# A change to a kernel

A Trainium2 kernel in raw Bass. Each change is traced through the code before it is run; then its result is given, and at the end why.

## The inputs

From the reference program:

~~~python
kernel_name = 'mk_decoder_preln_d1_seqx_r8_b0f0e4'
~~~

The reference program's inputs, by name, type and shape:

~~~text
x: float32 [64, 64, 128]
ctx_1024: float32 [64, 64, 128]
L0_attn_Wv: float32 [128, 128]
L0_attn_bv: float32 [128]
L0_attn_Wo: float32 [128, 128]
L0_attn_bo: float32 [128]
L0_ffn_router_w: float32 [7, 128]
L0_ffn_routing_bias: float32 [7]
L0_ffn_sw1: float32 [352, 128]
L0_ffn_sw2: float32 [128, 352]
L0_ffn_sw3: float32 [352, 128]
L0_ffn_ew1: float32 [7, 352, 128]
L0_ffn_ew2: float32 [7, 128, 352]
L0_ffn_ew3: float32 [7, 352, 128]
~~~

## The kernel

This version passes the check below. Parts that the changes do not touch are left out, as marked.

~~~python
from contextlib import ExitStack
import concourse.bass as bass
from concourse import mybir
P = 128
D = 128
S = 64
B = 64
H = 16
DK = D // H
NB = P // S
U = B // NB
G = 2
HG = H // G
HP = H // 2
E = 7
NE = E + 1
I = 352
NTOK = B * S
CH = 3
LAST = I - (CH - 1) * P
SLOTS = (NTOK + E * (P - 1)) // P
NROW = 4
HALF = D + 2
ROW = 2 * HALF
WT, TOK = D, D + 1
LATE = 25
EARLY = 4
SPLIT = 8
PATCHED = 4
RING = 8
CHUNK = 4
VW = 2 * 2 * DK
K_DIRECT = RING // CHUNK
NOWHERE = 1.0e6
EPS = 1e-5
KNEE = 8.0
Q_KNEE = 1.0 + 2.718281828459045 ** -KNEE
F32 = mybir.dt.float32
I32 = mybir.dt.int32
ALU = mybir.AluOpType
ACT = mybir.ActivationFunctionType
AX = mybir.AxisListType
def build(nc, x, ctxk, ctxv, wv, bv, wo, bo, rw, rb, wup, wdn, ident, hmask, tri, small, tokens, out):
    ctx = ExitStack()
    with ctx:
        def sb(name, shape, dt=F32):
            return ctx.enter_context(nc.sbuf_tensor(name, shape, dt))
        sems = {}
        def sem(name):
            if name not in sems:
                sems[name] = ctx.enter_context(nc.semaphore(name))
            return sems[name]
# ... lines 53 to 59 left out
        x_all = rows_all[:, :, HALF:HALF + D]
# ... lines 61 to 65 left out
        wup_sb = sb("wup_sb", [P, NE, 2 * I])
        wdn_sb = sb("wdn_sb", [P, NE, CH, D])
# ... lines 68 to 80 left out
        tri_sb = sb("tri_sb", [P, 2, P])
# ... lines 82 to 86 left out
        nowhere_row = sb("nowhere_row", [P, ROW])
# ... lines 88 to 95 left out
        NORM = {"s": 0, "p": 1, "x": 2}
# ... lines 97 to 110 left out
        psum = ctx.enter_context(nc.psum_tensor("psum", [P, 8, 512], F32))
        bank = [psum[:, i, :] for i in range(8)]
# ... lines 113 to 136 left out
        e1 = {n: sb(f"e1_{n}", [P, E]) for n in ("n", "tiles", "ctiles")}
        se_cmp = sb("se_cmp", [P, SLOTS, E])
        se_f = sb("se_f", [P, SLOTS])
        slot_expert = sb("slot_expert", [P, SLOTS], I32)
        ps_pre, ps_tot = bank[4][:, 0:E * U], bank[4][:, E * U:2 * E * U]
        load = lambda eng, dst, src, name: eng.dma_start(dst, src).then_inc(sem(name), 16)
        sums_of = lambda v, h2: v[S * h2:S * (h2 + 1), :].rearrange("p (a s e) -> p a s e", s=2, e=2 * DK)[
            :, :, 1, DK * h2:DK * (h2 + 1)]
        def at(unit):
            return unit + 1
        def steps(eng, body, n, head, tail, turn=2):
            for t in range(head):
                body(t, t % turn)
            with eng.Fori(0, (n - head - tail) // turn) as i:
                for k in range(turn):
                    body(i * turn + (head + k), (head + k) % turn)
            for t in range(n - tail, n):
                body(t, t % turn)
        LAG = {"norm": 0, "xT": 0, "proj": 1, "S_s": 1, "soft_s": 2, "out": 3, "xb": 3, "q": 4, "pv_x": 5, "on_x": 6, "st_x": 7}
        LAST_LAG = max(LAG.values())
        px_turn = lambda t: t + 1
        HT_BATCHES = [range(4 * n, 4 * n + 4) for n in range(7)] + [range(28, 30), range(30, 31), range(31, 32)]
        FIRST_HT = 33
        LAST_FULL = U + LAG["soft_s"]
        def phase_a(body, first=0, last=U + LAST_LAG):
            for t in range(first, last):
                u = {k: t - d for k, d in LAG.items()}
                body(t, u, lambda k: 0 <= u[k] < U)
        def wait_apart(eng, *waits):
            waits = [(name, value if isinstance(value, int) else eng.snap(eng.to_reg(value))) for name, value in waits]
            eng.wait_ge(sem("ready"), 1)
            for name, value in waits:
                eng.wait_ge(sem(name), value)
        def expert_of(s, engine):
            return nc.values_load_multi_w_load_instructions(
                slot_expert[0:1, s:s + 1] if isinstance(s, int) else slot_expert[0:1, bass.ds(s, 1)],
                engines=[engine], min_val=0, max_val=E - 1,
                skip_runtime_bounds_check_because="a count of 0/1 comparisons, clamped to E - 1 by DVE")[1][0]
        def early_unit(u):
            return isinstance(u, int) and u < 2
        def first_unit(u):
            return isinstance(u, int) and u < 1
        block = ctx.enter_context(nc.Block())
        o_dram = nc.dram_tensor("attention_out", (U, NB, H, S, DK), F32, kind="Internal").ap()
        o_rows = o_dram.rearrange("u b h q d -> (u b h q d)").rearrange("(u p c) -> u p c", p=P, c=D)
        hs_dram = nc.dram_tensor("sorted_rows", (SLOTS * P, ROW), F32, kind="Internal").ap()
        hs_halves = hs_dram.rearrange("r (k c) -> (r k) c", k=2)
        hs_tiles = hs_dram.rearrange("(s p) c -> p s c", p=P)
        kpack = nc.dram_tensor("cross_keys", (S, U, NB, D), F32, kind="Internal").ap()
        xv = x.rearrange("(u p) d -> p u d", p=P)
        @block.sync
        def _(sp):
# ... lines 189 to 198 left out
            def cross_keys(c, heads):
                units = slice(CHUNK * c, CHUNK * (c + 1))
                place = slice(CHUNK * (c % 2), CHUNK * (c % 2 + 1))
                for g in range(G):
                    for h in heads:
                        rows = slice(S * g + DK * h, S * g + DK * (h + 1))
                        if c >= K_DIRECT:
                            load(sp, kx[rows, place, :, h, :].rearrange("p u b k -> p (u b) k"),
                                 kpack[DK * h:DK * (h + 1), units, :, S * g:S * (g + 1)].rearrange("p u b k -> p (u b) k"),
                                 f"l_kx{c % 2}")
                            continue
                        for b in range(NB):
                            load(sp, kx[rows, place, b, h, :], ctxk[S * b + DK * h:S * b + DK * (h + 1), units, S * g:S * (g + 1)],
                                 f"l_kx{c % 2}")
            def cross_values(u):
                if u >= RING:
                    sp.wait_ge(sem("x_pv"), G * (u - RING + 1))
                for h2 in range(2):
                    rows = slice(S * h2, S * (h2 + 1))
                    load(sp, vx[rows, u % RING, :].rearrange("p (a e) -> p a e", e=VW)[:, :, DK * h2:DK * (h2 + 1)],
                         ctxv[rows, u, :].rearrange("p (a d) -> p a d", d=DK), f"l_vx{u % RING}")
            def keys(c, q, half):
                if c < 2 and q == 0 and half == 0:
                    sp.wait_ge(sem(f"kx_zero{c}"), 1)
                if c >= 2 and q == 0 and half == 0:
                    sp.wait_ge(sem("x_sc"), CHUNK * (c - 1))
                    sp.wait_ge(sem(f"k_packed{c // 2}"), 16 * NB)
                cross_keys(c, (2 * q + half,))
            def body(t, u, live):
                if live("out"):
                    sp.wait_ge(sem("s_on"), at(u["out"]))
                    for b in range(NB):
                        load(sp, o_dram[u["out"], b, :, :, :].rearrange("h q d -> q h d"),
                             on["s"][S * b:S * (b + 1), :, :, :].rearrange("p a c d -> p (a c) d"), "s_out")
                if 0 <= t - 2 < U:
                    if t == 2:
                        sp.wait_ge(sem("vx_ready"), 2)
                    cross_values(t - 2)
                if live("out"):
                    sp.wait_ge(sem("s_out"), 16 * NB * at(u["out"]))
                    if u["out"] >= 2:
                        sp.wait_ge(sem("s_oT"), at(u["out"]) - 2)
                    load(sp, orow[u["out"] % 2][:], o_rows[u["out"], :, :], f"w_rows{u['out'] % 2}")
                if t < U:
                    keys(t // CHUNK, t % CHUNK, 0)
                    keys(t // CHUNK, t % CHUNK, 1)
                for tile in prefill_of_step(t):
                    load(sp, hs_tiles[:, tile, :], nowhere_row[:, :], "prefilled")
                if t == U - 6:
                    load(sp, rb_sb[:], rb.partition_broadcast(P), "l_router")
                if t == U - 5:
                    load(sp, small_sb[:], small.partition_broadcast(P), "l_router")
                if t == U - 3:
                    load(sp, tok_sb[:], tokens, "l_router")
                if t == U - 2:
                    load(sp, tri_sb[:], tri, "l_router")
            def prefill_of_step(t):
                first, last = [min(max(s - 3, 0), U - 3) + min(max(s - 14, 0), SLOTS - U + 3) for s in (t, t + 1)]
                return range(first, last)
            sp.wait_ge(sem("nowhere"), 3)
            phase_a(body)
            sp.wait_ge(sem("b_sent"), 16 * LATE)
            sp.wait_ge(sem("h_sent"), 16 * (U - LATE))
            for s in range(SPLIT):
                if s >= 2:
                    sp.wait_ge(sem(f"c_row{s % 2}"), 16 * (s // 2))
                load(sp, hs_all[:, s, 0:HALF], hs_tiles[:, s, 0:HALF], f"c_row{s % 2}")
            sp.wait_ge(sem("x_sent"), 16 * (U - LATE))
# ... lines 267 to 275 left out
        N_FIRST, N_SECOND, N_ROUTER = 16 * 4, 16 * 3, 16 * 4
        V_UNIT = 16 * 2
        N_WEIGHT = 9
        def keys_landed(c):
            return sum(16 * H * (1 if d >= K_DIRECT else NB) for d in range(c % 2, c + 1, 2))
        @block.gpsimd
        def _(pool):
            nc.gpsimd.memset(mhalf[:], -0.5).then_inc(sem("ready"), 1)
            nc.gpsimd.memset(zero[:], 0.0).then_inc(sem("zeroed"), 1)
            for i in range(2):
                nc.gpsimd.memset(mv[i][:], 1.0).then_inc(sem("mv_set"), 1)
            nc.gpsimd.memset(nowhere_row[:, 0:TOK], 0.0).then_inc(sem("nowhere"), 1)
            nc.gpsimd.memset(nowhere_row[:, HALF:ROW], 0.0).then_inc(sem("nowhere"), 1)
            nc.gpsimd.memset(nowhere_row[:, TOK:HALF], NOWHERE).then_inc(sem("nowhere"), 1)
            nc.gpsimd.memset(et["pad"][:], 0.0).then_inc(sem("pad_zero"), 1)
            nc.gpsimd.memset(rows_all[:, :, HALF + D:ROW], 0.0).then_inc(sem("row_ends"), 1)
            pool.wait_ge(sem("row_ends"), 1)
            for i in range(2):
# ... lines 294 to 300 left out
            def normed(k, t, u, dst, free):
                i = t % 2
                if free is not None and u >= 1:
                    pool.wait_ge(sem(free), u)
                nc.gpsimd.tensor_scalar(dst, x_all[:, u, :], nmean[i][:, NORM[k]:NORM[k] + 1], rs[i][:, NORM[k]:NORM[k] + 1],
                                        ALU.add, ALU.mult).then_inc(sem(f"{k}_xn"), 1)
            def body(t, u, live):
# ... lines 308 to 326 left out
                if live("xb"):
                    if u["xb"] == 0:
                        pool.wait_ge(sem("obias"), 1)
                    pool.wait_ge(sem("p_xn"), at(u["xb"]))
                    nc.gpsimd.tensor_tensor(x_all[:, u["xb"], :], x_all[:, u["xb"], :], obias[:], ALU.add).then_inc(sem("p_xb"), 1)
                if live("q"):
                    pool.wait_ge(sem("s_mv"), at(u["q"]))
# ... lines 334 to 343 left out
                if live("proj"):
# ... lines 345 to 347 left out
                    nc.gpsimd.tensor_tensor(
                        k_s[:], pT[:].rearrange("p (b k) -> p b k", b=NB).unsqueeze(2).broadcast_to([P, NB, HG, S]),
                        hmask_sb[:, 0:HG].unsqueeze(1).unsqueeze(3).broadcast_to([P, NB, HG, S]), ALU.mult).then_inc(sem("s_khd"), 1)
                if live("norm") or live("st_x"):
                    pool.wait_ge(sem("px_rs"), px_turn(t))
# ... lines 353 to 364 left out
                if live("st_x"):
                    normed("x", t, u["st_x"], h_all[:, u["st_x"], :], None)
                if t == 2:
                    nc.gpsimd.memset(wdn_sb[0:P - LAST, :, CH - 1, :], 0.0).then_inc(sem("overlap_zero"), 1)
                    pool.wait_ge(sem("overlap_zero"), 1)
            phase_a(body)
            pool.wait_ge(sem("prefilled"), 16 * SLOTS)
            for n in range(EARLY):
                g = gT[n % 2][:].rearrange("p c q -> p (c q)")
                pool.wait_ge(sem("f_act"), at(n))
                pool.wait_ge(sem("up_out"), at(n))
                nc.gpsimd.tensor_tensor(g, g, early_up[n % 2], ALU.mult).then_inc(sem("early_g"), 1)
            pool.wait_ge(sem("x_xn"), U)
            pool.wait_ge(sem("weight_steps"), N_WEIGHT)
            pool.wait_ge(sem("placed"), 3)
            def scatter(table, where, n, rows, name):
                pool.indirect_dma_start(
                    out=table, out_offset=bass.IndirectOffsetOnAxis(ap=where[:, n:n + 1], axis=0),
                    in_=rows, in_offset=None).then_inc(sem(name), 16)
            def pause(k):
                if k >= 1:
                    pool.wait_ge(sem("paused"), k)
                nc.gpsimd.memset(rest, 0.0).then_inc(sem("paused"), 1)
# ... lines 388 to 397 left out
            def put_rows(p):
                pool.indirect_dma_start(
                    out=out, out_offset=bass.IndirectOffsetOnAxis(ap=token[p][:, 0:1], axis=0),
                    in_=yrow[p][:, :], in_offset=None,
                    bounds_check=NTOK - 1, oob_is_err=False).then_inc(sem(f"c_put{p}"), 16)
            def put(s, p):
                wait_apart(pool, ("f_y", at(s + U)))
                put_rows(p)
            for s in range(PATCHED):
                pool.wait_ge(sem("f_y"), at(s + U))
                pool.wait_ge(sem(f"c_x{s}"), 16)
                nc.gpsimd.tensor_tensor(yrow[s][:], yrow[s][:], hs_all[:, s, HALF:HALF + D], ALU.add).then_inc(sem("patched"), 1)
                pool.wait_ge(sem("patched"), s + 1)
                put_rows(s)
# ... lines 412 to 419 left out
        def _(pe):
            def keep_clock(n, into):
                for _ in range(n):
                    nc.tensor.matmul(into[:, 0:2 * P], nowhere_row[:, 0:P], nowhere_row[:, 0:2 * P], start=True, stop=True)
# ... lines 424 to 427 left out
            def scores(k, u, q, keys):
                if u >= 1:
                    pe.wait_ge(sem(f"{k}_prT"), G * u)
                for g, b in ((0, 0), (1, 1), (0, 1), (1, 0)):
                    last = nc.tensor.matmul(ps_s[k][g][S * b:S * (b + 1), :], q[S * g:S * (g + 1), S * b:S * (b + 1)],
                                            keys[S * g:S * (g + 1), b, :, :].rearrange("p h k -> p (h k)"),
                                            start=True, stop=True)
                last.then_inc(sem(f"{k}_sc"), 1)
            def turn(k, u, g):
                pe.wait_ge(sem(f"{k}_exp"), G * u + g + 1)
                for i in range(4):
                    last = nc.tensor.transpose(ps_s[k][g][:, i * P:(i + 1) * P],
                                               pr[k][:, g, 2 * i:2 * i + 2, :].rearrange("p h k -> p (h k)"), id_sb[:])
                last.then_inc(sem(f"{k}_turn"), 1)
            def weigh(k, u, g, values):
                pe.wait_ge(sem(f"{k}_prT"), G * u + g + 1)
                if g == 0 and u >= 1:
                    pe.wait_ge(sem(f"{k}_on"), u)
                for b in range(NB):
                    for i in range(4):
                        pair = NB * (4 * g + i) + b
                        last = nc.tensor.matmul(ps_wT[k][VW * i:VW * (i + 1), g, S * b:S * (b + 1)],
                                                values[:, VW * pair:VW * (pair + 1)],
                                                prT[k][:, g, i, S * b:S * (b + 1)], start=True, stop=True,
                                                tile_position=(0, VW * i))
                last.then_inc(sem(f"{k}_pv"), 1)
            def turn_back(k, u):
                pe.wait_ge(sem(f"{k}_oe"), at(u))
                for g in range(G):
                    last = nc.tensor.transpose(ps_w[k][:, P * g:P * (g + 1)], oT[k][:, g, :], id_sb[:])
                last.then_inc(sem(f"{k}_ot"), 1)
            def turn_rows(n):
                if n >= 2:
                    pe.wait_ge(sem("r_hTall"), n - 1)
                pe.wait_ge(sem("x_xn"), HT_BATCHES[n][-1] + 1)
                for k, unit in enumerate(HT_BATCHES[n]):
                    last = nc.tensor.transpose(bank[n % 2][:, P * k:P * (k + 1)], h_all[:, unit, :], id_sb[:])
                last.then_inc(sem("r_hT"), 1)
            def route(n):
                pe.wait_ge(sem("r_hTall"), n + 1)
                for unit in HT_BATCHES[n]:
                    nc.tensor.matmul(ps_r[:, unit, :], hT_all[:, unit, :], rw_sb[:], start=True, stop=True).then_inc(sem("r_r"), 1)
            def query(u):
                pe.wait_ge(sem("s_xn"), at(u))
                nc.tensor.transpose(ps_qT, xn["s"][:], id_sb[:]).then_inc(sem("s_qT"), 1)
            def cross_scores(u):
                if u % CHUNK == 0:
                    pe.wait_ge(sem(f"l_kx{u // CHUNK % 2}"), keys_landed(u // CHUNK))
                pe.wait_ge(sem("x_q"), at(u))
                scores("x", u, qT, kx[:, u % RING, :, :, :])
            def cross_weighed(u):
                pe.wait_ge(sem(f"l_vx{u % RING}"), V_UNIT * (u // RING + 1))
                weigh("x", u, 0, vx[:, u % RING, :])
                weigh("x", u, 1, vx[:, u % RING, :])
            def turn_output(u):
                pe.wait_ge(sem(f"w_rows{u % 2}"), 16 * (u // 2 + 1))
                if u == 0:
                    pe.wait_ge(sem("obias"), 1)
                if u >= 1:
                    pe.wait_ge(sem("x_q"), u)
                nc.tensor.transpose(ps_oT, orow[u % 2][:], id_sb[:]).then_inc(sem("s_oT"), 1)
            def project(u):
                pe.wait_ge(sem("s_onT"), at(u))
                nc.tensor.matmul(ps_wo, onT[:], wo_sb[:], start=True, stop=True).then_inc(sem("s_wo"), 1)
            def body(t, u, live):
                if live("q"):
                    query(u["q"])
                if live("proj"):
                    pe.wait_ge(sem("p_xnT"), at(u["proj"]))
                    for b in range(NB):
                        for j in range(4):
                            h2, k = j // 2, S * b + VW * (j % 2)
                            last = nc.tensor.matmul(
                                ps_v[VW * j:VW * (j + 1), S * b:S * (b + 1)], xnT[:, k:k + VW],
                                wv_sb[:].rearrange("p (a c d) -> p c a d", a=HP, c=2)[:, h2, :, :], start=True, stop=True,
                                tile_position=(0, VW * j))
                    last.then_inc(sem("p_pv"), 1)
                    for j in range(4):
                        rows = slice(VW * j, VW * (j + 1))
                        last = nc.tensor.matmul(ps_pT[rows, :], wv_sb[:, rows], xnT[:], start=True, stop=True, tile_position=(0, VW * j))
                    last.then_inc(sem("p_p"), 1)
                if t in (2, 3):
                    keep_clock(4, bank[3])
                if live("on_x"):
                    turn_back("x", u["on_x"])
                if live("q"):
                    cross_scores(u["q"])
                if live("soft_s"):
                    turn("s", u["soft_s"], 0)
# ... lines 517 to 550 left out
                    pe.wait_ge(sem("l_second"), N_SECOND)
                    pe.wait_ge(sem("bvrows"), 1)
                    nc.tensor.matmul(ps_bias, bvrows_sb[:], wo_sb[:], start=True, stop=True).then_inc(sem("bias"), 1)
            phase_a(body, last=LAST_FULL)
            query(U - 2)
            turn_back("x", U - 4)
            cross_scores(U - 2)
            cross_weighed(U - 3)
            route(0)
            turn_rows(2)
            turn_output(U - 1)
            project(U - 1)
            turn("x", U - 2, 0)
            turn("x", U - 2, 1)
            turn_rows(3)
            query(U - 1)
            turn_back("x", U - 3)
            cross_scores(U - 1)
            cross_weighed(U - 2)
            route(1)
            turn_rows(4)
            route(2)
            turn("x", U - 1, 0)
            turn("x", U - 1, 1)
            turn_back("x", U - 2)
            route(3)
            cross_weighed(U - 1)
            turn_rows(5)
            turn_back("x", U - 1)
            route(4)
            turn_rows(6)
            route(5)
            turn_rows(7)
            route(6)
            turn_rows(8)
            route(7)
            turn_rows(9)
            route(8)
            route(9)
            pe.wait_ge(sem("l_w"), 16 * (2 * NE + 4 * CH))
            pe.wait_ge(sem("overlap_zero"), 1)
            pe.wait_ge(sem("r_hTall"), len(HT_BATCHES))
            def up(n, p, weights, tokens):
                for ps, first, done in ((ps_gate, 0, "f_gate"), (ps_up, I, "f_up")):
                    for c in range(CH):
                        start = first + min(c * P, I - P)
                        last = nc.tensor.matmul(ps[p][:, c * P:(c + 1) * P], weights[:, start:start + P], tokens,
                                                start=True, stop=True)
                    last.then_inc(sem(done), 1)
            def down(n, p, expert):
                if isinstance(n, int) and n < EARLY:
                    pe.wait_ge(sem("early_g"), at(n))
                else:
                    pe.wait_ge(sem("f_g"), at(n) - EARLY)
                if isinstance(n, int) and 2 <= n < EARLY + 2:
                    pe.wait_ge(sem("y_out"), at(n) - 2)
                elif not early_unit(n):
                    pe.wait_ge(sem("f_y"), at(n) - 2)
                for c in range(CH):
                    last = nc.tensor.matmul(ps_y[p], gT[p][:, c, :], wdn_sb[:, expert, c, :], start=(c == 0), stop=(c == CH - 1))
                last.then_inc(sem("f_down"), 1)
            def shared_up(n, p):
                up(n, p, wup_sb[:, E, :], hT_all[:, n, :])
            def shared(n, p):
                down(n, p, E)
                shared_up(n + 2, p)
            def early_bank(n):
                pe.wait_ge(sem("f_act"), at(n) - 2)
                pe.wait_ge(sem("up_out"), at(n) - 2)
# ... lines 620 to 622 left out
            shared_up(2, 0)
            pe.wait_ge(sem("l_router"), N_ROUTER)
            pe.wait_ge(sem("chosen"), 1)
            by_et = rt["oh"][:].rearrange("p u e -> p e u")
            nc.tensor.matmul(ps_pre, tri_sb[:, 0, :], by_et, start=True, stop=True)
            nc.tensor.matmul(ps_tot, tri_sb[:, 1, :], by_et, start=True, stop=True).then_inc(sem("counted"), 1)
            for n in range(EARLY):
                down(n, n % 2, E)
# ... lines 631 to 640 left out
            def to_hT(s, p):
                pe.wait_ge(sem("c_fx"), at(s))
                if not early_unit(s):
                    pe.wait_ge(sem("f_hT"), at(s) - 2)
                nc.tensor.transpose(ps_fhT[p], fx[p][:], id_sb[:]).then_inc(sem("c_hT"), 1)
            def routed_up(s, p):
                pe.wait_ge(sem("c_w"), at(s))
                pe.wait_ge(sem("f_hT"), at(s))
                up(s + U, p, wtile[p][:], fhT[p][:])
            def routed(s, p):
                tail = isinstance(s, int)
                down(s + U, p, expert_of(s, mybir.EngineType.PE))
                if not (tail and s + 3 >= SLOTS):
                    to_hT(s + 3, 1 - p)
                if not (tail and s + 2 >= SLOTS):
                    routed_up(s + 2, p)
            pe.wait_ge(sem("experts"), 1)
            to_hT(0, 0)
            to_hT(1, 1)
            down(U - 2, 0, E)
            routed_up(0, 0)
            down(U - 1, 1, E)
            to_hT(2, 0)
            routed_up(1, 1)
            steps(pe, routed, SLOTS, 2, 4)
        @block.scalar
        def _(act):
            act.wait_ge(sem("zeroed"), 1)
            vx_all, kx_second = ring[:, RING * NB * HG * S:], kx[:, CHUNK:RING, :, :, :].rearrange("p u b h k -> p (u b h k)")
            nc.scalar.copy(vx_all, zero[:, 0:1].broadcast_to([P, RING * 4 * P])).then_inc(sem("vx_zero"), 1)
            act.wait_ge(sem("ready"), 1)
            nc.scalar.activation(warm[:], mhalf[:, 0:1], ACT.Exp)
            act.wait_ge(sem("v_ones"), 4)
            def exp(k, t, u, g):
                act.wait_ge(sem(f"{k}_sub"), G * u + g + 1)
                if k == "x":
                    act.wait_ge(sem("s_rs"), at(u))
                nc.scalar.activation(pr[k][:, g, :, :], pr[k][:, g, :, :], ACT.Exp,
                                     scale=rs[t % 2][:, 0:1] if k == "x" else float(DK) ** -0.5).then_inc(sem(f"{k}_exp"), 1)
            def turned(k, u, g):
                act.wait_ge(sem(f"{k}_turn"), G * u + g + 1)
                if u >= 1:
                    act.wait_ge(sem(f"{k}_pv"), G * (u - 1) + g + 1)
                nc.scalar.copy(prT[k][:, g, :, :].rearrange("p i q -> p (i q)"), ps_s[k][g]).then_inc(sem(f"{k}_prT"), 1)
            def evicted(k, u):
                act.wait_ge(sem(f"{k}_pv"), G * at(u))
                if u >= 1:
                    act.wait_ge(sem(f"{k}_ot"), u)
                nc.scalar.copy(oT[k][:], ps_wT[k]).then_inc(sem(f"{k}_oe"), 1)
            def bulk_of_step(t):
                if t in (2, 6, 10, 14, 18, 22):
                    load(act, x_all[:, t + 6:t + 10, :], xv[:, t + 6:t + 10, :], f"l_x{t + 6}")
                if t in (3, 4, 7, 8, 11, 12):
                    c, b = t // 4 + 1 - (t % 4 == 0), (t + 1) % 4
                    units = slice(RING * c, RING * (c + 1))
                    load(act, kpack[:, units, b, :], ctxk[S * b:S * (b + 1), units, :], f"k_packed{c}")
                if 9 <= t < 9 + 2 * NE:
                    e, half = (t - 9) // 2, slice(I * ((t - 9) % 2), I * ((t - 9) % 2 + 1))
                    load(act, wup_sb[:, e, half], wup[:, e, half], "l_w")
                if 19 <= t < 19 + 4 * CH:
                    c, experts = (t - 19) // 4, slice(2 * ((t - 19) % 4), 2 * ((t - 19) % 4 + 1))
                    rows = slice(0 if c < CH - 1 else P - LAST, P)
                    load(act, wdn_sb[rows, experts, c, :], wdn[experts, c * P:min((c + 1) * P, I), :].rearrange("e i c -> i e c"), "l_w")
            def turned_rows(n):
                act.wait_ge(sem("r_hT"), n + 1)
                units = HT_BATCHES[n]
                nc.scalar.copy(hT_all[:, units[0]:units[-1] + 1, :].rearrange("p u d -> p (u d)"),
                               bank[n % 2][:, 0:P * len(units)]).then_inc(sem("r_hTall"), 1)
            def query(u):
                act.wait_ge(sem("s_qT"), at(u))
                if u >= 1:
                    act.wait_ge(sem("x_sc"), u)
                nc.scalar.copy(qT[:], ps_qT).then_inc(sem("x_q"), 1)
            def output(u):
                act.wait_ge(sem("s_oT"), at(u))
                if u >= 1:
                    act.wait_ge(sem("s_wo"), u)
                nc.scalar.copy(onT[:], ps_oT).then_inc(sem("s_onT"), 1)
            def body(t, u, live):
                if live("pv_x"):
                    turned("x", u["pv_x"], 0)
                    turned("x", u["pv_x"], 1)
                if live("q"):
                    query(u["q"])
                if live("proj"):
                    act.wait_ge(sem("p_p"), at(u["proj"]))
                    act.wait_ge(sem("p_pv"), at(u["proj"]))
                    if u["proj"] >= 1:
                        act.wait_ge(sem("s_khd"), u["proj"])
                        act.wait_ge(sem("s_sc"), u["proj"])
                    nc.scalar.activation(pT[:], ps_pT, ACT.Identity, bias=bv_sb[:, 0:1]).then_inc(sem("p_pT"), 1)
                if live("soft_s"):
                    exp("s", t, u["soft_s"], 0)
                    exp("s", t, u["soft_s"], 1)
                if live("proj"):
                    if u["proj"] >= 2:
                        act.wait_ge(sem("s_pv"), G * (u["proj"] - 1))
                    for h2 in range(2):
                        rows = slice(S * h2, S * (h2 + 1))
                        last = nc.scalar.copy(v_s[u["proj"] % 2][rows, :].rearrange("p (a b e) -> p b a e", a=HP, b=NB)[:, :, :, DK * h2:DK * (h2 + 1)],
                                              ps_v[rows, :].rearrange("p (b a d) -> p b a d", a=HP, b=NB))
                    last.then_inc(sem("p_v"), 1)
                if live("soft_s"):
                    turned("s", u["soft_s"], 0)
                    turned("s", u["soft_s"], 1)
                bulk_of_step(t)
                if live("pv_x"):
                    evicted("x", u["pv_x"])
                if live("soft_s"):
                    evicted("s", u["soft_s"])
                if live("out"):
                    output(u["out"])
                if live("q"):
                    exp("x", t, u["q"], 0)
                if live("xT"):
                    act.wait_ge(sem("p_xT"), at(u["xT"]))
                    if u["xT"] >= 1:
                        act.wait_ge(sem("p_p"), u["xT"])
                        act.wait_ge(sem("p_pv"), u["xT"])
                    nc.scalar.copy(xnT[:], ps_xT).then_inc(sem("p_xnT"), 1)
                if t == 1:
                    act.wait_ge(sem("vx_zero"), 1)
                    for h2 in range(2):
                        ones = sums_of(vx[:, :, :].rearrange("p u c -> p (u c)"), h2)
                        nc.scalar.activation(ones, zero[S * h2:S * (h2 + 1), 0:1].unsqueeze(2).broadcast_to(list(ones.shape)),
                                             ACT.Exp).then_inc(sem("vx_ready"), 1)
                if t == 2:
                    nc.scalar.copy(kx_second, zero[:, 0:1].broadcast_to([P, CHUNK * NB * HG * S])).then_inc(sem("kx_zero1"), 1)
                if live("q"):
                    exp("x", t, u["q"], 1)
# ... lines 771 to 786 left out
            evicted("x", U - 2)
            turned_rows(4)
            exp("x", step[U - 1], U - 1, 0)
            exp("x", step[U - 1], U - 1, 1)
            turned("x", U - 1, 0)
            turned("x", U - 1, 1)
            turned_rows(5)
            evicted("x", U - 1)
            for n in range(6, len(HT_BATCHES)):
                turned_rows(n)
            def silu(n, p):
                act.wait_ge(sem("f_gate"), at(n))
                if not early_unit(n):
                    act.wait_ge(sem("f_down"), at(n) - 2)
                nc.scalar.activation(gT[p][:].rearrange("p c q -> p (c q)"), ps_gate[p][:, 0:CH * P],
                                     ACT.Silu).then_inc(sem("f_act"), 1)
            act.wait_ge(sem("clipped"), 1)
            nc.scalar.activation(rt["q"][:], rt["cl"][:], ACT.Exp, scale=-1.0).then_inc(sem("exped"), 1)
            def up_out(n, p):
                act.wait_ge(sem("f_up"), at(n))
                if n >= 2:
                    act.wait_ge(sem("early_g"), at(n) - 2)
                nc.scalar.copy(early_up[p], ps_up[p][:, 0:CH * P]).then_inc(sem("up_out"), 1)
            def y_out(n, p):
                act.wait_ge(sem("f_down"), at(n))
                nc.scalar.copy(early_y[n], ps_y[p]).then_inc(sem("y_out"), 1)
# ... lines 813 to 823 left out
            def tile_weights(s, p):
                if not early_unit(s):
                    act.wait_ge(sem("f_up"), at(s + U) - 2)
                nc.scalar.copy(wtile[p][:], wup_sb[:, expert_of(s, mybir.EngineType.Activation), :]).then_inc(sem("c_w"), 1)
            def routed_hT(s, p):
                act.wait_ge(sem("c_hT"), at(s))
                if not early_unit(s):
                    act.wait_ge(sem("f_up"), at(s + U) - 2)
                nc.scalar.copy(fhT[p][:], ps_fhT[p]).then_inc(sem("f_hT"), 1)
            def routed(s, p):
                if not (isinstance(s, int) and s + 1 >= SLOTS):
                    silu(s + (U + 1), 1 - p)
                if not (isinstance(s, int) and s + 3 >= SLOTS):
                    routed_hT(s + 3, 1 - p)
                    tile_weights(s + 3, 1 - p)
            act.wait_ge(sem("experts"), 1)
            tile_weights(0, 0)
            silu(U - 2, 0)
            tile_weights(1, 1)
            silu(U - 1, 1)
            routed_hT(0, 0)
            routed_hT(1, 1)
            silu(U, 0)
# ... lines 847 to 850 left out
        def _(dve):
            done = [0]
            def link(ins):
                done[0] += 1
                ins.then_inc(sem("chain"), 1)
                dve.wait_ge(sem("chain"), done[0])
            def moments(k, u):
                if u >= 1:
                    dve.wait_ge(sem(f"{k}_mv"), u)
                nc.vector.bn_stats(st[k][:], x_all[:, u, :]).then_inc(sem(f"{k}_st"), 1)
            def mean_variance(k, t, u):
                dve.wait_ge(sem(f"{k}_st"), at(u))
                dve.wait_ge(sem("mv_set"), 2)
                if k == "s" and u >= 2:
                    dve.wait_ge(sem("s_ve"), u - 1)
                    dve.wait_ge(sem("s_xn"), u - 1)
                if k != "s" and t >= 2:
                    dve.wait_ge(sem("px_ve"), px_turn(t - 2))
                    dve.wait_ge(sem("px_mean"), px_turn(t - 2))
                nc.vector.bn_aggr(mv[t % 2][:, NORM[k], :], st[k][:]).then_inc(sem(f"{k}_mv"), 1)
            def scores_of(k, g):
                return ps_s[k][g].rearrange("p (h k) -> p h k", h=HG)
            both = lambda k: (psum[:, 0:2, :] if k == "s" else psum[:, 2:4, :]).rearrange("p g (h k) -> p g h k", h=HG)
            def maxima(k, u):
                dve.wait_ge(sem(f"{k}_sc"), at(u))
                nc.vector.tensor_reduce(mx[k][:], both(k), AX.X, ALU.max).then_inc(sem(f"{k}_mx"), G)
            def soften_both(k, u):
                dve.wait_ge(sem(f"{k}_mx"), G * at(u))
                if u >= 1:
                    dve.wait_ge(sem(f"{k}_turn"), G * u)
                nc.vector.tensor_tensor(pr[k][:], both(k), mx[k][:].unsqueeze(3).broadcast_to([P, G, HG, S]),
                                        ALU.subtract).then_inc(sem(f"{k}_sub"), G)
            def soften(k, u, g):
                dve.wait_ge(sem(f"{k}_mx"), G * u + g + 1)
                if u >= 1:
                    dve.wait_ge(sem(f"{k}_turn"), G * (u - 1) + g + 1)
                nc.vector.tensor_tensor(pr[k][:, g, :, :], scores_of(k, g), mx[k][:, g, :].unsqueeze(2).broadcast_to([P, HG, S]),
                                        ALU.subtract).then_inc(sem(f"{k}_sub"), 1)
            weighed = lambda k: ps_w[k].rearrange("p (a s c d) -> p a s c d", a=HP, s=2, c=2)
            def invert(k, u):
                dve.wait_ge(sem(f"{k}_ot"), at(u))
                nc.vector.reciprocal(rden[k][:], weighed(k)[:, :, 1, :, 0]).then_inc(sem(f"{k}_rden"), 1)
            def normalise(k, u):
                dve.wait_ge(sem(f"{k}_rden"), at(u))
                if k == "s" and u >= 1:
                    dve.wait_ge(sem("s_out"), 16 * NB * u)
                if k == "x" and u >= 1:
                    dve.wait_ge(sem("x_x"), u)
                nc.vector.tensor_tensor(on[k][:], weighed(k)[:, :, 0, :, :], rden[k][:].unsqueeze(3).broadcast_to([P, HP, 2, DK]),
                                        ALU.mult).then_inc(sem(f"{k}_on"), 1)
            X_LOADS = {0: "l_x0", 2: "l_x1", 8: "l_x8", 12: "l_x12", 16: "l_x16", 20: "l_x20", 24: "l_x24", 28: "l_x28"}
            def body(t, u, live):
                if live("st_x"):
                    dve.wait_ge(sem("x_x"), at(u["st_x"]))
                    moments("x", u["st_x"])
                if live("norm"):
                    if u["norm"] in X_LOADS:
                        dve.wait_ge(sem(X_LOADS[u["norm"]]), 16)
                    moments("p", u["norm"])
                if live("out"):
                    invert("s", u["out"])
                    normalise("s", u["out"])
                if live("q"):
                    dve.wait_ge(sem("p_xb"), at(u["q"]))
                    dve.wait_ge(sem("s_wo"), at(u["q"]))
                    nc.vector.tensor_tensor(x_all[:, u["q"], :], ps_wo, x_all[:, u["q"], :], ALU.add).then_inc(sem("s_x"), 1)
                if live("st_x"):
                    mean_variance("x", t, u["st_x"])
                if live("q"):
                    dve.wait_ge(sem("s_x"), at(u["q"]))
                    moments("s", u["q"])
                if live("norm"):
                    mean_variance("p", t, u["norm"])
                if live("q"):
                    mean_variance("s", t, u["q"])
                if live("soft_s"):
                    maxima("s", u["soft_s"])
                    soften("s", u["soft_s"], 0)
                    soften("s", u["soft_s"], 1)
                if live("on_x"):
                    invert("x", u["on_x"])
                    normalise("x", u["on_x"])
                if live("q"):
                    maxima("x", u["q"])
                    soften_both("x", u["q"])
                if t == 1:
                    nc.vector.memset(kx[:, 0:CHUNK, :, :, :], 0.0).then_inc(sem("kx_zero0"), 1)
                    dve.wait_ge(sem("l_first"), N_FIRST)
                    dve.wait_ge(sem("l_bv"), 16)
                    link(nc.vector.tensor_reduce(dmask[:], id_sb[:].rearrange("p (h d) -> p d h", d=DK), AX.X, ALU.add))
                    link(nc.vector.tensor_tensor(bvall_sb[:].rearrange("p (h d) -> p h d", d=DK),
                                                 bvall_sb[:].rearrange("p (h d) -> p h d", d=DK),
                                                 dmask[:, :].unsqueeze(1).broadcast_to([P, H, DK]), ALU.mult))
                    link(nc.vector.tensor_reduce(bvh[:], bvall_sb[:].rearrange("p (h d) -> p h d", d=DK), AX.X, ALU.add))
                    nc.vector.tensor_copy(bvrows_sb[:].rearrange("p (b h r) -> p b h r", b=NB, h=H),
                                          bvh[:, :].unsqueeze(1).unsqueeze(3).broadcast_to([P, NB, H, S // H])).then_inc(sem("bvrows"), 1)
                if t == 2:
                    dve.wait_ge(sem("l_second"), N_SECOND)
                    dve.wait_ge(sem("bias"), 1)
                    nc.vector.tensor_tensor(obias[:], ps_bias, bo_sb[:], ALU.add).then_inc(sem("obias"), 1)
            phase_a(body)
            def gated(n, p):
                dve.wait_ge(sem("f_act"), at(n))
                dve.wait_ge(sem("f_up"), at(n))
                g = gT[p][:].rearrange("p c q -> p (c q)")
                nc.vector.tensor_tensor(g, g, ps_up[p][:, 0:CH * P], ALU.mult).then_inc(sem("f_g"), 1)
            def shared_row(n, p):
                early = isinstance(n, int) and n < EARLY
                dve.wait_ge(sem("y_out" if early else "f_down"), at(n))
                nc.vector.scalar_tensor_tensor(
                    x_all[:, n, :], early_y[n] if early else ps_y[p], r1["c1"][:, n:n + 1] if isinstance(n, int) else r1["c1"][:, bass.ds(n, 1)],
                    x_all[:, n, :], ALU.mult, ALU.add).then_inc(sem("f_y"), 1)
            def b_step(n, k):
                gated(n + 1, (k + 1) % 2)
                if not first_unit(n):
                    shared_row(n - 1, (k - 1) % 2)
# ... lines 967 to 969 left out
            dve.wait_ge(sem("l_router"), N_ROUTER)
# ... lines 971 to 1020 left out
            PEEL = 6
# ... lines 1022 to 1033 left out
            nc.vector.tensor_scalar(slot_expert[:], se_f[:], float(E - 1), None, ALU.min).then_inc(sem("experts"), 1)
# ... lines 1035 to 1037 left out
            def routed_in(s, p, landed):
                dve.wait_ge(sem(f"c_row{p}"), landed)
                if not early_unit(s):
                    dve.wait_ge(sem("c_hT"), at(s) - 2)
                nc.vector.tensor_copy(fx[p][:], hs_all[:, s, 0:D]).then_inc(sem("c_fx"), 1)
# ... lines 1043 to 1055 left out
            def c_step(s, k, landed, put):
                if not (isinstance(s, int) and s + 1 >= SLOTS):
                    gated(s + (U + 1), (k + 1) % 2)
                if landed is not None:
                    routed_in(s + 4, k % 2, landed)
                if not first_unit(s):
                    routed_row(s - 1, (k - 1) % 2, (k - 1) % NROW, put)
# ... lines 1063 to 1070 left out
            CPEEL = 10
# ... lines 1072 to 1080 left out
def kernel(**inputs):
# ... lines 1082 to 1106 left out
    aps = [nc.dram_tensor(k, v.shape, mybir.dt.from_np(v.dtype), kind="ExternalInput").ap() for k, v in arrays.items()]
    out = nc.dram_tensor("out", (NTOK, D), F32, kind="ExternalOutput").ap()
# ... lines 1109 to 1112 left out
~~~

## The check

Each version is built for the chip and then run in the instruction-level simulator with its race detector on. The run must end, and the outputs must be finite and agree with the reference within bounds. A version can fail by a data race, a semaphore race, a deadlock, NaN or inf, wrong values, a read of memory that it has not written, or a refusal by the build. The simulator fills memory that was never written with NaN and refuses most reads of bytes that still belong to an earlier tile.

## Change 1, to the kernel above

~~~diff
--- before.py
+++ after.py
@@ -140,6 +140,9 @@
         slot_expert = sb("slot_expert", [P, SLOTS], I32)
         ps_pre, ps_tot = bank[4][:, 0:E * U], bank[4][:, E * U:2 * E * U]
         load = lambda eng, dst, src, name: eng.dma_start(dst, src).then_inc(sem(name), 16)
+        def down_weights(eng, c, experts, name):
+            rows = slice(0 if c < CH - 1 else P - LAST, P)
+            load(eng, wdn_sb[rows, experts, c, :], wdn[experts, c * P:min((c + 1) * P, I), :].rearrange("e i c -> i e c"), name)
         sums_of = lambda v, h2: v[S * h2:S * (h2 + 1), :].rearrange("p (a s e) -> p a s e", s=2, e=2 * DK)[
             :, :, 1, DK * h2:DK * (h2 + 1)]
         def at(unit):
@@ -222,7 +225,7 @@
                     sp.wait_ge(sem(f"kx_zero{c}"), 1)
                 if c >= 2 and q == 0 and half == 0:
                     sp.wait_ge(sem("x_sc"), CHUNK * (c - 1))
-                    sp.wait_ge(sem(f"k_packed{c // 2}"), 16 * NB)
+                    sp.wait_ge(sem(f"k_packed{c // 2}"), 16 * NB * 2)
                 cross_keys(c, (2 * q + half,))
             def body(t, u, live):
                 if live("out"):
@@ -243,20 +246,23 @@
                     keys(t // CHUNK, t % CHUNK, 0)
                     keys(t // CHUNK, t % CHUNK, 1)
                 for tile in prefill_of_step(t):
-                    load(sp, hs_tiles[:, tile, :], nowhere_row[:, :], "prefilled")
-                if t == U - 6:
+                    load(sp, hs_tiles[:, tile, 0:HALF], nowhere_row[:, 0:HALF], "prefilled")
+                if t == U - 4:
                     load(sp, rb_sb[:], rb.partition_broadcast(P), "l_router")
-                if t == U - 5:
+                if t == U - 3:
                     load(sp, small_sb[:], small.partition_broadcast(P), "l_router")
-                if t == U - 3:
+                if t == U - 2:
                     load(sp, tok_sb[:], tokens, "l_router")
-                if t == U - 2:
-                    load(sp, tri_sb[:], tri, "l_router")
             def prefill_of_step(t):
                 first, last = [min(max(s - 3, 0), U - 3) + min(max(s - 14, 0), SLOTS - U + 3) for s in (t, t + 1)]
                 return range(first, last)
             sp.wait_ge(sem("nowhere"), 3)
             phase_a(body)
+            load(sp, tri_sb[:], tri, "l_router")
+            for e in range(E):
+                load(sp, wup_sb[:, e, :], wup[:, e, :], "l_w")
+            for c in range(CH):
+                down_weights(sp, c, slice(0, E), "l_w")
             sp.wait_ge(sem("b_sent"), 16 * LATE)
             sp.wait_ge(sem("h_sent"), 16 * (U - LATE))
             for s in range(SPLIT):
@@ -463,9 +469,9 @@
                 for k, unit in enumerate(HT_BATCHES[n]):
                     last = nc.tensor.transpose(bank[n % 2][:, P * k:P * (k + 1)], h_all[:, unit, :], id_sb[:])
                 last.then_inc(sem("r_hT"), 1)
-            def route(n):
+            def route(n, half=None):
                 pe.wait_ge(sem("r_hTall"), n + 1)
-                for unit in HT_BATCHES[n]:
+                for unit in HT_BATCHES[n] if half is None else HT_BATCHES[n][2 * half:2 * half + 2]:
                     nc.tensor.matmul(ps_r[:, unit, :], hT_all[:, unit, :], rw_sb[:], start=True, stop=True).then_inc(sem("r_r"), 1)
             def query(u):
                 pe.wait_ge(sem("s_xn"), at(u))
@@ -506,8 +512,8 @@
                         rows = slice(VW * j, VW * (j + 1))
                         last = nc.tensor.matmul(ps_pT[rows, :], wv_sb[:, rows], xnT[:], start=True, stop=True, tile_position=(0, VW * j))
                     last.then_inc(sem("p_p"), 1)
-                if t in (2, 3):
-                    keep_clock(4, bank[3])
+                if t in (1, 2, 3):
+                    keep_clock(1 if t == 1 else 4, bank[3])
                 if live("on_x"):
                     turn_back("x", u["on_x"])
                 if live("q"):
@@ -554,40 +560,42 @@
             phase_a(body, last=LAST_FULL)
             query(U - 2)
             turn_back("x", U - 4)
+            route(0, 0)
             cross_scores(U - 2)
             cross_weighed(U - 3)
-            route(0)
+            route(0, 1)
+            route(1, 0)
             turn_rows(2)
             turn_output(U - 1)
+            route(1, 1)
             project(U - 1)
+            turn_rows(3)
             turn("x", U - 2, 0)
             turn("x", U - 2, 1)
-            turn_rows(3)
             query(U - 1)
             turn_back("x", U - 3)
+            route(2, 0)
             cross_scores(U - 1)
             cross_weighed(U - 2)
-            route(1)
+            route(2, 1)
             turn_rows(4)
-            route(2)
+            route(3, 0)
+            route(3, 1)
             turn("x", U - 1, 0)
             turn("x", U - 1, 1)
             turn_back("x", U - 2)
-            route(3)
+            route(4, 0)
             cross_weighed(U - 1)
-            turn_rows(5)
+            route(4, 1)
             turn_back("x", U - 1)
-            route(4)
-            turn_rows(6)
-            route(5)
-            turn_rows(7)
-            route(6)
+            for n in range(5, 8):
+                turn_rows(n)
+                route(n)
             turn_rows(8)
-            route(7)
             turn_rows(9)
             route(8)
             route(9)
-            pe.wait_ge(sem("l_w"), 16 * (2 * NE + 4 * CH))
+            pe.wait_ge(sem("l_shared"), 16 * (2 + CH))
             pe.wait_ge(sem("overlap_zero"), 1)
             pe.wait_ge(sem("r_hTall"), len(HT_BATCHES))
             def up(n, p, weights, tokens):
@@ -655,6 +663,7 @@
                 if not (tail and s + 2 >= SLOTS):
                     routed_up(s + 2, p)
             pe.wait_ge(sem("experts"), 1)
+            pe.wait_ge(sem("l_w"), 16 * (E + CH))
             to_hT(0, 0)
             to_hT(1, 1)
             down(U - 2, 0, E)
@@ -688,19 +697,19 @@
                     act.wait_ge(sem(f"{k}_ot"), u)
                 nc.scalar.copy(oT[k][:], ps_wT[k]).then_inc(sem(f"{k}_oe"), 1)
             def bulk_of_step(t):
-                if t in (2, 6, 10, 14, 18, 22):
-                    load(act, x_all[:, t + 6:t + 10, :], xv[:, t + 6:t + 10, :], f"l_x{t + 6}")
-                if t in (3, 4, 7, 8, 11, 12):
-                    c, b = t // 4 + 1 - (t % 4 == 0), (t + 1) % 4
-                    units = slice(RING * c, RING * (c + 1))
+                x_steps, k_steps = (6, 7, 8, 9, 10, 15, 16, 17, 18, 23, 24, 25), (2, 3, 4, 5, 11, 12, 13, 14, 19, 20, 21, 22)
+                if t in x_steps:
+                    first = RING + 2 * x_steps.index(t)
+                    load(act, x_all[:, first:first + 2, :], xv[:, first:first + 2, :], f"l_x{first // 4 * 4}")
+                if t in k_steps:
+                    c, b, half = k_steps.index(t) // 4 + 1, k_steps.index(t) // 2 % 2, k_steps.index(t) % 2
+                    units = slice(RING * c + CHUNK * half, RING * c + CHUNK * (half + 1))
                     load(act, kpack[:, units, b, :], ctxk[S * b:S * (b + 1), units, :], f"k_packed{c}")
-                if 9 <= t < 9 + 2 * NE:
-                    e, half = (t - 9) // 2, slice(I * ((t - 9) % 2), I * ((t - 9) % 2 + 1))
-                    load(act, wup_sb[:, e, half], wup[:, e, half], "l_w")
-                if 19 <= t < 19 + 4 * CH:
-                    c, experts = (t - 19) // 4, slice(2 * ((t - 19) % 4), 2 * ((t - 19) % 4 + 1))
-                    rows = slice(0 if c < CH - 1 else P - LAST, P)
-                    load(act, wdn_sb[rows, experts, c, :], wdn[experts, c * P:min((c + 1) * P, I), :].rearrange("e i c -> i e c"), "l_w")
+                if t in (26, 27):
+                    half = slice(I * (t - 26), I * (t - 25))
+                    load(act, wup_sb[:, E, half], wup[:, E, half], "l_shared")
+                if t in (28, 29, 30):
+                    down_weights(act, t - 28, slice(E, NE), "l_shared")
             def turned_rows(n):
                 act.wait_ge(sem("r_hT"), n + 1)
                 units = HT_BATCHES[n]
@@ -790,9 +799,8 @@
             exp("x", step[U - 1], U - 1, 1)
             turned("x", U - 1, 0)
             turned("x", U - 1, 1)
-            turned_rows(5)
             evicted("x", U - 1)
-            for n in range(6, len(HT_BATCHES)):
+            for n in range(5, len(HT_BATCHES)):
                 turned_rows(n)
             def silu(n, p):
                 act.wait_ge(sem("f_gate"), at(n))
@@ -837,6 +845,7 @@
                     routed_hT(s + 3, 1 - p)
                     tile_weights(s + 3, 1 - p)
             act.wait_ge(sem("experts"), 1)
+            act.wait_ge(sem("l_w"), 16 * (E + CH))
             tile_weights(0, 0)
             silu(U - 2, 0)
             tile_weights(1, 1)
@@ -898,14 +907,14 @@
                     dve.wait_ge(sem("x_x"), u)
                 nc.vector.tensor_tensor(on[k][:], weighed(k)[:, :, 0, :, :], rden[k][:].unsqueeze(3).broadcast_to([P, HP, 2, DK]),
                                         ALU.mult).then_inc(sem(f"{k}_on"), 1)
-            X_LOADS = {0: "l_x0", 2: "l_x1", 8: "l_x8", 12: "l_x12", 16: "l_x16", 20: "l_x20", 24: "l_x24", 28: "l_x28"}
+            X_LOADS = {0: ("l_x0", 16), 2: ("l_x1", 16), **{n: (f"l_x{n}", 32) for n in range(RING, U, 4)}}
             def body(t, u, live):
                 if live("st_x"):
                     dve.wait_ge(sem("x_x"), at(u["st_x"]))
                     moments("x", u["st_x"])
                 if live("norm"):
                     if u["norm"] in X_LOADS:
-                        dve.wait_ge(sem(X_LOADS[u["norm"]]), 16)
+                        dve.wait_ge(sem(X_LOADS[u["norm"]][0]), X_LOADS[u["norm"]][1])
                     moments("p", u["norm"])
                 if live("out"):
                     invert("s", u["out"])
~~~

### Trace

1. The diff in order.
 - `down_weights`: a helper that loads `wdn_sb`.
 - `keys`: the `k_packed` wait goes from 32 to 64.
 - Prefill: only columns `0:HALF` of `hs_tiles`. The `l_router` loads shift, and `tri_sb` goes after `phase_a`.
 - SP gains ten `l_w` loads.
 - PE: `route` gains halves, `keep_clock` runs at t = 1, the tail is reordered, and there are waits on `l_shared` and `l_w`.
 - ACT: `bulk_of_step` is retimed, `turned_rows(5)` moves, and an `l_w` wait is added.
 - DVE: `X_LOADS` now holds counts.

2. Can the key packing be read early? `k_steps` has 12 entries. Indices 0..3 (t = 2..5) give c = 1 with (b, half) = (0,0), (0,1), (1,0), (1,1), covering units 8..11 and 12..15. That is 4 loads x 16 = 64 = `16 * NB * 2`. SP reads c = 2 at t = 8. Indices 4..7 (t = 11..14) serve t = 16, and the last four (t = 19..22) serve t = 24. Each wait takes the full total of its semaphore, so partial increments of two DMAs cannot satisfy it, which is the hazard the Trainium skill names under why a DMA increments by 16. Closed.

3. Do the x loads cover all units? `first = 8 + 2*index`: index 0 (t = 6) loads 8..9 and index 1 (t = 7) loads 10..11, both on `l_x8`, wait 32, used at DVE t = 8. Index 4 (t = 10) and index 5 (t = 15) fill `l_x16`, used at t = 16. Index 10 (t = 24) and index 11 (t = 25) fill `l_x28`, used at t = 28. Keys from `range(8, 32, 4)` match the names. The destination columns are `HALF:HALF + D`, apart from the pool memset at `HALF + D:ROW`.

4. Expert weights: `l_shared` gets 2 + 3 loads and PE waits 16*(2+3) = 80. These cover `wup_sb[:, E]` in halves 0:352 and 352:704 and `wdn_sb[:, E]`. `l_w` gets 7 + 3 = 10 loads, waits 160 on PE and on ACT. ACT's `tile_weights(0, 0)` and PE's routed `down` come after those waits. For c = 2, rows 32:128 take `wdn` rows 256:352, 96 each; rows 0:32 are zeroed by Pool, guarded by `overlap_zero`. Only shared work precedes the `l_w` waits, so no expert weight is read early.

5. Router inputs: `l_router` still receives four loads (rb, small, tok, tri), and `N_ROUTER` = 64 is waited by DVE and PE. SP issues tri after its `phase_a`, which needs nothing that follows `chosen`. No cycle.

6. `keep_clock` at t = 1 reads `nowhere_row[:, 0:256]` and writes `bank[3]`. Who orders the memsets first? The wait `p_xnT >= 1` sits before it, and that chain runs through ACT's copy, PE's transpose and Pool's first normalisation, issued after the memsets and after the wait on `row_ends`. Cross scores reach bank 3 only from t = 4. The three memsets still fill all 260 columns.

7. Can the new PE order cycle? `route(4, 0)` needs `r_hTall >= 5`; ACT's `turned_rows(4)` comes before `exp("x", ..., U - 1, 0)`, and PE issues `turn_rows(4)` before both. `evicted("x", U - 2)` needs `cross_weighed(U - 2)`, also earlier on PE. `turned_rows(5)` now follows `evicted("x", U - 1)`; PE has `cross_weighed(U - 1)`, `turn_back("x", U - 1)`, then `turn_rows(5)`, so it agrees. `route(0, 0)` and `route(1, 0)` need ACT's `turned_rows(0)` and `(1)`, which lie in unprinted lines; not decided here.

8. Banks: `route(0, 0)` can now run beside ACT's copy of `ps_qT`, and `route(1, 1)` beside the copy of `ps_oT`. The Trainium skill says any two engines on one bank and quadrant collide. The placement of `ps_r`, `ps_qT` and `ps_oT` is in lines left out, so this stays a possibility only.

9. Prefill. SLOTS = (4096 + 7*127)//128 = 38, so `hs_dram` has 4864 rows and only 4096 tokens are scattered; 768 rows are padding. The old line wrote all of `0:ROW` with `nowhere_row`. The new line writes columns 0:130 only. For a padding row, who writes columns 130:260? The scatters place one row per token, so they write other rows. `hs_dram` is `kind="Internal"`, so it is not an input either. Nobody writes them.

10. Is that half read? Pool's patch computes `yrow[s] + hs_all[:, s, HALF:HALF + D]` over all 128 partitions for tiles 0..3, and `x_sent` guards the load of second halves on SP (lines partly left out). The load takes whole tiles, padding included. `routed_row` is left out, but only the first four tiles are patched and the residual must enter the other 34 by some read of the same columns. A tile that ends an expert's run has padding rows, so NaN fill from those rows enters an elementwise operand.

11. Does a line mask it? The `TOK` column of padding rows is still 1.0e6, so `put_rows` with `bounds_check=NTOK - 1, oob_is_err=False` drops the row, and `out` itself gets no NaN. `fx` takes columns `0:D`, which stay zero, so no transpose or matmul spreads NaN to other tokens. The NaN therefore exists only in `hs_all` and `yrow`, on the way. The check also fails for NaN on the way and for a read of memory never written. The kernel's own memset of `HALF + D:ROW`, columns no result uses, only avoids unset bytes in whole-row transfers.

12. Weighing: the counts in steps 2 to 5 close. The unprinted bank map and ACT order leave small possibilities. The missing second-half prefill is met on every schedule unless the dropped rows are tolerated. The forecast is NaN from padding rows in the routed residual, with a pass if NaN in discarded rows is let through.

Verdict before the run: it produces NaN or inf (chance of passing: 40 in 100).

### Result

The version produced NaN or inf.

~~~text
NonfiniteError: sorted_rows has 14040 nan elements, 84.375%
~~~

## Trying a fix

Steps 9 and 10 found it. The message's 14040 is 108 rows of 130 columns, and 84.375% makes the access 16640 elements, a 128-row half tile: 108 rows unwritten, likely padding. The `prefilled` load must again write columns `HALF:ROW`.

~~~diff
--- before.py
+++ after.py
@@ -247,5 +247,5 @@
                     keys(t // CHUNK, t % CHUNK, 1)
                 for tile in prefill_of_step(t):
-                    load(sp, hs_tiles[:, tile, 0:HALF], nowhere_row[:, 0:HALF], "prefilled")
+                    load(sp, hs_tiles[:, tile, :], nowhere_row[:, :], "prefilled")
                 if t == U - 4:
                     load(sp, rb_sb[:], rb.partition_broadcast(P), "l_router")
~~~

Every row of `hs_dram` gets all 260 columns from `nowhere_row`, whose three memsets SP already waits for, before Pool's wait for `16 * SLOTS` releases the scatters. The number of loads and the count of `prefilled` stay the same, and no space is added. The remaining risk is a bank collision or another fault in the retimed parts; the failed run likely passed most of these before it read the second halves. Chance of passing: 88 in 100.

The patched version passed the check.

The pass confirms that the missing writer of `HALF:ROW` was the failing read's fault, and the patched version was not run on a chip. The patch cures it by defining the bytes before any scatter and adds no wait. It gives up the narrowed prefill, one line of the change. "must again write" is too strong for that one load: any loads that land before the scatters would do. "likely padding" and "likely passed most" are guesses at left-out lines and order.

## Why change 1 failed

The deciding rule comes from the check: memory never written holds NaN, and a load that reads it as float32 fails the version even where the result is later dropped. Before the change, the whole-row prefill gave every padding row its second half, and Pool's wait on `prefilled` kept it ahead of the scatters. The reader is likely an SP load of a second half after `x_sent`, in lines left out.

On a chip those bytes would be stale HBM data. The padding row's `TOK` remains 1.0e6 and `put_rows` drops it through `bounds_check=NTOK - 1`. The printed patch is elementwise per row, so likely only the checker objects. `routed_row` and the building of `token` are left out; a chip was not run.

The trace in hindsight. Steps 9 and 10 decided it.

Step 11 is false in "exists only in `hs_all` and `yrow`": the message finds the NaN in `sorted_rows` itself. Step 12's "in the routed residual" is likewise downstream of the reported place. Its open doubt, a pass if NaN in discarded rows is let through, is settled: the check does not let it through.

Step 10 leaned on left-out load lines and `routed_row`. Steps 7 and 8 left the ACT order and bank map open. The patched version keeps that PE order and passes, so no deadlock or reported conflict arose in the simulator; the bank question on a chip was not run.

To carry over. When a prefill of a padded DRAM table is narrowed to some columns, count the rows the scatters leave out and find a writer for every column that later whole-tile loads read, even where those rows are dropped at the output.
